# A change to a kernel

A Trainium2 kernel in raw Bass. Each change is traced through the code before it is run; then its result is given, and at the end why.

## The inputs

From the reference program:

~~~python
kernel_name = 'mk_flamingo_gated_d1_seqx_r4_48e99e'
~~~

The reference program's inputs, by name, type and shape:

~~~text
x: float32 [4, 1024, 256]
ctx_1024: float32 [4, 77, 256]
_lenS2: int32 [4]
g_xattn: float32 [1]
g_ffn: float32 [1]
L0_xattn_W: float32 [256, 256]
L0_xattn_b: float32 [256]
L0_ffn_router_w: float32 [8, 256]
L0_ffn_w_gate: float32 [8, 512, 256]
L0_ffn_w_up: float32 [8, 512, 256]
L0_ffn_w_down: float32 [8, 256, 512]
~~~

## The kernel

This version passes the check below. Parts that the changes do not touch are left out, as marked.

~~~python
import concourse.bass as bass
from concourse import mybir
from contextlib import ExitStack
F32 = mybir.dt.float32
F32R = mybir.dt.float32r
F16 = mybir.dt.float16
BF16 = mybir.dt.bfloat16
I32 = mybir.dt.int32
U32 = mybir.dt.uint32
ALU = mybir.AluOpType
ACT = mybir.ActivationFunctionType
AX = mybir.AxisListType
P = 128
BATCH, SEQ, D = 4, 1024, 256
CTX = 77
NE, HID, TOPK = 8, 512, 2
N = BATCH * SEQ
DC, HC = D // P, HID // P
G = 4
GROUPS = N // (G * P)
NT = N // P
QT = SEQ // P
KR = 96
RW = NE + 1
OW = D + RW
EPS = 1e-5
MASKED = -float(2 ** 100)
PT = 2 * P
PAIRS = (TOPK * N - NE) // PT + NE
LEAST = TOPK * N // PT
TILES = 2 * PAIRS
UNITS = TOPK * NT
CU = TOPK * G
CHUNK = 2 * CU
ROW = D + NE
CW = D
XR = 4
AHEAD = XR
DOWN = 2 * HID
HALVES, HW = DC, DOWN + HC // DC * D
PARTS = 4
PW = HALVES * HW // PARTS
HALF = HID // 2
DW = HC // DC * D
XS = 5
RANKS = G * NE
COUNTS, LIST = 2 * RANKS, P
def moe_flamingo(nc, x, xT, ctx_rows, ctxT, lens, g_x, g_f, w_rows, wT, b_row, b_col, router, weights, out):
    xn_rows = nc.dram_tensor("xn_rows", (N + P, ROW), F32, kind="Internal").ap()
    es = ExitStack()
    with es:
        def sb(name, shape, dt=F32, stack=es):
            return stack.enter_context(nc.sbuf_tensor(name, shape, dt))
        def pb(name, shape, stack):
            return stack.enter_context(nc.psum_tensor(name, shape, F32))
        def sem(name):
            return es.enter_context(nc.semaphore(name))
# ... lines 58 to 90 left out
        iota_p = sb("iota_p", [P, P], F16, a)
        iota_t = sb("iota_t", [P, TILES, CHUNK], F16, a)
        code = sb("code", [P, NT], F32, a)
        pad_row = sb("pad_row", [P, 1], F32, a)
# ... lines 95 to 115 left out
        mi = sb("mi", [P, G, NE], U32, a)
        oh = sb("oh", [P, GROUPS, TOPK, G, NE], BF16, a)
        picks = sb("picks", [P, GROUPS, G, NE], BF16, a)
        pairs = sb("pairs", [P, 2, NE], F32, a)
# ... lines 120 to 127 left out
        po = sb("po", [P, TOPK, G, NE], F32, a)
        rank = sb("rank", [P, UNITS], I32, a)
        low_i = sb("low_i", [P, CU], I32, a)
        low = sb("low", [P, UNITS], F32, a)
        high = sb("high", [P, UNITS], I32, a)
        starts = sb("starts", [P, UNITS, NE], BF16, a)
        first = sb("first", [P, UNITS], F32, a)
        col = sb("col", [P, UNITS], F16, a)
        sign = sb("sign", [P, TILES], F32, a)
        size = sb("size", [P, TILES], F32, a)
        none = sb("none", [P, TILES], F32, a)
        shift = sb("shift", [P, TILES], F32, a)
        J = sb("J", [1, PAIRS], F32, a)
        nti = sb("nti", [P, NE], I32, a)
        nts = sb("nts", [P, NE], I32, a)
        ntf = sb("ntf", [P, NE], F32, a)
        cum = sb("cum", [P, NE], F32, a)
        start = sb("start", [P, NE], BF16, a)
        one8 = sb("one8", [P, NE], F32, a)
        past = sb("past", [1, PAIRS, NE], F32, a)
        tex = sb("tex", [1, PAIRS], F32, a)
        xg = sb("xg", [P, XS * G, D], F32, a)
        pay = sb("pay", [P, 2, G, ROW], F32, a)
        at_low = sb("at_low", [P, UNITS, P], F16, a)
        at_tile = sb("at_tile", [P, UNITS // CHUNK, TILES, CHUNK], F16, a)
        S = pb("S", [P, 2, 512], a)
        ET = pb("ET", [P, 512], a)
        L = pb("L", [P, 512], a)
        O = pb("O", [P, G // 2, 512], a)
        M = pb("M", [P, 512], a)
        W = pb("W", [P, 512], a)
        a.close()
        xt = sb("xt", [P, 2 * XR, ROW])
        xtT = sb("xtT", [P, 2, 2, DC, PT], F32R)
        gu = sb("gu", [P, 2, 2, DC, 2, HALF], F32R)
        dn = sb("dn", [P, 2, 2, DC, DW], F32R)
        hid = sb("hid", [P, 2, 2, PT])
        hT = sb("hT", [P, 2, HC, PT], F32R)
        y = sb("y", [P, 2, 2, D])
        XT = pb("XT", [P, DC, PT], es)
        GT = pb("GT", [P, 2, 512], es)
        UP = pb("UP", [P, 2, 512], es)
        Y = pb("Y", [P, 2, 512], es)
# ... lines 171 to 192 left out
        dve_steps = sem("dve_steps")
# ... lines 194 to 215 left out
        carry_ready = sem("carry_ready")
        ranks_ready = sem("ranks_ready")
        rows_ready = sem("rows_ready")
        places_ready = sem("places_ready")
        low_ready = sem("low_ready")
        counts_ready = sem("counts_ready")
        tile_iota = sem("tile_iota")
        tile_hot = sem("tile_hot")
# ... lines 224 to 252 left out
        KEYS, GATES, ROUTER, VALUES = 16 * 2, 16 * 2, 16 * 2, 16 * 2
        def slot_of(g):
            return g % XS * G
        def rows(g, t):
            return xg[:, slot_of(g) + t]
        def gate_up_of(e, q):
            return raw[:, bass.ds(e, 1), :].rearrange("p e (h n) -> p (e h) n", h=HALVES)[:, :, 0:DOWN].rearrange(
                "p h (w n) -> p h w n", w=2)[:, :, :, q * HALF:(q + 1) * HALF]
        def down_of(e):
            return raw[:, bass.ds(e, 1), :].rearrange("p e (h n) -> p (e h) n", h=HALVES)[:, :, DOWN:HW]
        def each_pair(eng, turn):
            with eng.Fori(0, LEAST // XR) as i:
                carried = None
                for s in range(XR):
                    carried = turn(XR * i + s, s, i, carried)
            used = eng.value_load(pairs_used[:], min_val=LEAST, max_val=PAIRS)
            def rest(j, carried):
                if j < PAIRS:
                    with eng.If(used > j):
                        rest(j + 1, turn(j, j % XR, j // XR, carried, PAIRS - 1 - j))
            rest(LEAST, None)
            return used
        block = es.enter_context(nc.Block())
        @block.sync
        def _(sp):
# ... lines 278 to 281 left out
            def load_x(g):
                sp.dma_start(xg[:, slot_of(g):slot_of(g) + G], x_v[:, g * G:(g + 1) * G, :]
                             ).then_inc(x_loaded[g % 3], 16)
            def load_xT(g):
                sp.dma_start(xTg[:, g % 2], xT_v[:, :, g * G * P:(g + 1) * G * P]).then_inc(xT_loaded[g % 2], 16)
            def load_weights(e, parts):
                if 0 < e < 4 and parts[0] == 0:
                    sp.wait_ge(raw_loaded, 16 * PARTS * e)
                for part in parts:
                    sp.dma_start(raw[:, e, part * PW:(part + 1) * PW],
                                 weights[e].rearrange("p h n -> p (h n)")[:, part * PW:(part + 1) * PW]
                                 ).then_inc(raw_loaded, 16)
            def store_xn(g):
                sp.wait_ge(rows_ready, g + 1)
                sp.dma_start(xn_v[:, g * G:(g + 1) * G, :], pay[:, g % 2]).then_inc(xn_stored[g % 2], 16)
# ... lines 297 to 300 left out
            sp.sem_inc(y_ready, Y_READY0)
            sp.dma_start(kr[CTX:CTX + NE, :, :], router.unsqueeze(1).to_broadcast([NE, BATCH, D])
                         ).then_inc(keys_loaded, 16)
            sp.dma_start(kr[0:CTX, :, :], ctx_rows.rearrange("b k d -> k b d")).then_inc(keys_loaded, 16)
# ... lines 305 to 348 left out
            def rest(j):
                if j + AHEAD < PAIRS:
                    with sp.If(used > j):
                        sp.wait_ge(tile_loaded[(j + AHEAD) % XR], 32 * ((j + AHEAD) // XR + 1))
                        rest(j + 1)
# ... lines 354 to 357 left out
        def _(pool):
# ... lines 359 to 373 left out
            gp.memset(krT[:, :, :, CTX + NE:KR], 1.0)
            gp.memset(one8[:], 1.0)
            gp.memset(tri[:], 1.0)
            gp.memset(carry[:, 0], 0.0)
# ... lines 378 to 389 left out
            gp.dma_start(out[N:N + P, :], pad_tile[:, 0:D]).then_inc(y_added, Y_ADDED0)
            gp.iota(iota_t[:], [[1, TILES], [0, CHUNK]], base=0, channel_multiplier=0, **exact).then_inc(tile_iota, 1)
            pool.wait_ge(gates_ready, 1)
            done = [0]
            def step(ins):
                done[0] += 1
                ins.then_inc(pool_steps, 1)
                pool.wait_ge(pool_steps, done[0])
            def normed_rows(k):
                q = k % 2
                pool.wait_ge(bias2_ready, k + 1)
                if k >= 2:
                    pool.wait_ge(xn_stored[q], 16 * (k // 2))
                for t in range(G):
                    gp.tensor_scalar(pay[:, q, t, 0:D], rows(k, t), rstd2[:, q, t:t + 1], nmr2[:, q, t:t + 1],
                                     ALU.mult, ALU.add)
            def routed(k):
                q = k % 2
                pool.wait_ge(chosen, k + 1)
                gp.tensor_tensor(picks[:, k], oh[:, k, 0], oh[:, k, 1], ALU.add).then_inc(picks_ready, 1)
                pool.wait_ge(gap_exp_ready, k + 1)
                gp.tensor_scalar(ed1[:], ed[:, q], 1.0, None, ALU.add).then_inc(gap_sum_ready, 1)
                if k == GROUPS - 1:
                    return
                pool.wait_ge(picks_ready, k + 1)
                step(gp.tensor_tensor(pairs[:], picks[:, k, 0:2], picks[:, k, 2:4], ALU.add))
                step(gp.tensor_tensor(npicks[:], pairs[:, 0], pairs[:, 1], ALU.add))
                if k > 0:
                    pool.wait_ge(carry_ready, k)
                gp.tensor_tensor(carry[:, k + 1], carry[:, k], npicks[:], ALU.add).then_inc(carry_ready, 1)
            def weighed(k):
                q = k % 2
                both = [P, TOPK, G, NE]
                pool.wait_ge(share_ready, k + 1)
                step(gp.tensor_scalar(wk[:, 0], rw[:], gates[:, 1:2], None, ALU.mult))
                step(gp.tensor_tensor(wk[:, 1], wk[:, 0], ed[:, q], ALU.mult))
                step(gp.tensor_tensor(cw[:], oh[:, k], wk[:].unsqueeze(3).to_broadcast(both), ALU.mult))
                gp.tensor_tensor(pay[:, q, :, CW:ROW], cw[:, 0], cw[:, 1], ALU.add).then_inc(rows_ready, 1)
            for k in range(GROUPS):
                routed(k)
                normed_rows(k)
                weighed(k)
            def gather(j, t):
                s = j % XR
                if j >= XR:
                    pool.wait_ge(y_ready, 2 * (j - XR) + t + 1 + Y_READY0)
                gp.indirect_dma_start(out=xt[:, 2 * s + t, :], out_offset=None, in_=xn_rows,
                                      in_offset=bass.IndirectOffsetOnAxis(ap=idx[:, 2 * j + t:2 * j + t + 1], axis=0)
                                      ).then_inc(tile_loaded[s], 16)
            def add(j, t):
                pool.wait_ge(y_added, 16 * (2 * j + t) + Y_ADDED0)
                pool.wait_ge(y_ready, 2 * j + t + 1 + Y_READY0)
                gp.indirect_dma_start(
                    out=out, out_offset=bass.IndirectOffsetOnAxis(ap=idx[:, 2 * j + t:2 * j + t + 1], axis=0),
                    in_=y[:, j % 2, t, :], in_offset=None, compute_op=ALU.add).then_inc(y_added, 16)
            pool.wait_ge(idx_ready, 1)
            pool.wait_ge(pads_stored, 16)
# ... lines 447 to 453 left out
            for j in range(LEAST):
                for t in range(2):
                    add(j, t)
                    gather(j + AHEAD, t)
            used = pool.value_load(pairs_used[:], min_val=LEAST, max_val=PAIRS)
            def rest(j):
                if j < PAIRS:
                    with pool.If(used > j):
                        for t in range(2):
                            add(j, t)
                            if j + AHEAD < PAIRS:
                                gather(j + AHEAD, t)
                        rest(j + 1)
            rest(LEAST)
        @block.scalar
        def _(act):
            def load(dst, src, done):
                act.dma_start(dst, src).then_inc(done, 16)
            load(lens_i[:], lens.to_broadcast([G, BATCH]), lens_loaded)
            load(graw[:, 0:1], g_x.to_broadcast([P, 1]), gates_loaded)
            load(graw[:, 1:2], g_f.to_broadcast([P, 1]), gates_loaded)
            load(w_sb[:], w_rows.rearrange("(c p) d -> p c d", p=P), router_loaded)
            load(bcol[:], b_col, router_loaded)
            load(wT_sb[:, :, 0:D], wT.rearrange("(c p) d -> p c d", p=P), values_loaded)
            load(ctxT_sb[:], ctxT.rearrange("(c p) k -> p c k", p=P), values_loaded)
            load(brow[:], b_row.to_broadcast([CTX, D]), bias_loaded)
            act.wait_ge(gates_loaded, GATES)
            nc.scalar.activation(gates[:], graw[:], ACT.Tanh).then_inc(gates_ready, 1)
# ... lines 482 to 485 left out
            def sum_squares(g, tiles):
                act.wait_ge(x_loaded[g % 3], 16 * (g // 3 + 1))
                act.wait_ge(negmean_ready, g + 1)
                for t in tiles:
                    last = nc.scalar.activation(squares[:, t], rows(g, t), ACT.Square, bias=negmean[:, g % 2, t:t + 1],
                                                accum_out=ssq[:, g % 2, t:t + 1])
                if t == G - 1:
                    last.then_inc(ssq_ready, 1)
            def sum_squares2(k):
                act.wait_ge(negmean2_ready, k + 1)
                for t in range(G):
                    act.wait_ge(rows_added, k * G + t + 1)
                    last = nc.scalar.activation(squares2[:, t], rows(k, t), ACT.Square, bias=negmean2[:, k % 2, t:t + 1],
                                                accum_out=ssq[:, k % 2, G + t:G + t + 1])
                last.then_inc(ssq2_ready, 1)
            def inverse_sqrt(n):
                act.wait_ge(var_ready, n + 1)
                nc.scalar.activation(lnv[:], ve[:, n % 2], ACT.Ln).then_inc(ln_ready, 1)
                act.wait_ge(ln_ready, n + 1)
                nc.scalar.activation(rt0[:], lnv[:], ACT.Exp, scale=-0.5).then_inc(rsqrt_ready, 1)
            def exponentials(g):
                q = g % 2
                act.wait_ge(negmax_ready, g + 1)
                for t in range(G):
                    last = nc.scalar.activation(ex[:, q, t], S[:, q, t * KR:t * KR + CTX], ACT.Exp,
                                                bias=nb[:, q, t:t + 1], scale=rt[:, q, t:t + 1],
                                                accum_out=rs[:, q, t:t + 1])
                last.then_inc(exp_ready, 1)
            def copy_expT(g):
                act.wait_ge(expT_ready, g + 1)
                nc.scalar.copy(eT[:], ET[0:CTX, :]).then_inc(expT_copied, 1)
            def exp_gap(k):
                act.wait_ge(gap_ready, k + 1)
                nc.scalar.activation(ed[:, k % 2], dl[:], ACT.Exp, scale=float(D) ** 0.5).then_inc(gap_exp_ready, 1)
            every, front, back = range(G), range(G // 2), range(G // 2, G)
            sum_squares(0, every)
# ... lines 522 to 546 left out
            def weights_of(j):
                return act.value_load(pair_expert[0:1, bass.ds(j, 1)], min_val=0, max_val=NE - 1)
            def cut_gate_up(j, e, q):
                act.wait_ge(up_ready, 2 * j + q - 1)
                nc.scalar.copy(gu[:, 0, q], gate_up_of(e, q)).then_inc(gu_high[q], 1)
            def cut_down(j, e, b):
                act.wait_ge(down_ready, 2 * j - 2 + DOWN0)
                nc.scalar.copy(dn[:, 0, b], down_of(e)).then_inc(dn_high, 1)
            def tile_highs(j, b):
                act.wait_ge(xT_ready, j + 1)
                nc.scalar.copy(xtT[:, b, 0], XT[:]).then_inc(x_high, 1)
            def silu(j, q):
                act.wait_ge(gate_ready, 2 * j + q + 1)
                act.wait_ge(hid_low, 2 * j + q - 1 + LOW0)
                nc.scalar.activation(hid[:, q].rearrange("p h t -> p (h t)"), GT[:, q], ACT.Silu).then_inc(silu_ready, 1)
            def hid_highs(j, q):
                act.wait_ge(hid_ready, 2 * j + q + 1 + HID0)
                nc.scalar.copy(hT[:, 0, 2 * q:2 * q + 2], hid[:, q]).then_inc(hid_high, 1)
            def weigh(j, s, e):
                for t in range(2):
                    act.wait_ge(y_added, 32 * j + 16 * t - 48 + Y_ADDED0)
                    act.wait_ge(down_ready, 2 * j + t + 1 + DOWN0)
                    nc.scalar.mul(y[:, s % 2, t], Y[:, t, 0:D], xt[:, 2 * s + t, bass.ds(e + CW, 1)]).then_inc(y_ready, 1)
# ... lines 570 to 579 left out
            silu(0, 0)
            def turn(j, s, i, known=None, behind=2):
                e, e1 = known or (weights_of(j), weights_of(j + 1) if behind > 0 else None)
                e2 = None
                if behind > 0:
                    act.wait_ge(raw_loaded, 16 * PARTS * (e1 + 1))
# ... lines 586 to 597 left out
                weigh(j, s, e)
                return (e1, e2) if e2 is not None else None
            each_pair(act, turn)
        @block.vector
        def _(dve):
            v = nc.vector
            tt, ts, stt = v.tensor_tensor, v.tensor_scalar, v.scalar_tensor_tensor
            both = [P, TOPK, G, NE]
            def per_expert(a):
                return a.unsqueeze(2).to_broadcast([P, G, NE])
            v.memset(ve[:], 1.0).then_inc(setup_steps, 1)
            dve.wait_ge(lens_loaded, 16)
# ... lines 610 to 612 left out
            for b in range(BATCH):
                ts(krow[:, b], kpos[:].rearrange("p t k -> p (t k)"), lens_f[:, b:b + 1], MASKED, ALU.is_ge, ALU.mult)
                ts(qrow[:, b], qpos[:], lens_f[:, b:b + 1], None, ALU.is_ge).then_inc(masks_ready, 1)
            steps = [0]
            def mark(ins):
                steps[0] += 1
                ins.then_inc(dve_steps, 1)
                return steps[0]
            def after(step):
                dve.wait_ge(dve_steps, step)
# ... lines 623 to 628 left out
            after(averaged)
            ts(kr[:, 0], kr[:, 0], kmv[:, 0, 0:1], None, ALU.subtract).then_inc(keys_centred, 1)
            after(measured)
            for b in range(1, BATCH):
                averaged = mark(v.bn_aggr(kmv[:, b], kst[:, b]))
            after(averaged)
            for b in range(1, BATCH):
                ts(kr[:, b], kr[:, b], kmv[:, b, 0:1], None, ALU.subtract).then_inc(keys_centred, 1)
            dve.wait_ge(pool_consts, 4)
            def by_tile(g):
                return S[:, g % 2, 0:G * KR].rearrange("p (t k) -> p t k", t=G)
            def negated_means(g):
                dve.wait_ge(scores_ready, g + 1)
                ts(negmean[:, g % 2], by_tile(g)[:, :, CTX + NE], -1.0 / D, None, ALU.mult).then_inc(negmean_ready, 1)
            def maxima(g):
                return mark(v.tensor_reduce(mx[:, g % 2], by_tile(g)[:, :, 0:CTX], axis=AX.X, op=ALU.max))
            def router_part(g):
                return mark(v.tensor_copy(sr[:, g % 2], by_tile(g)[:, :, CTX:CTX + RW]))
            def first_variances(g):
                dve.wait_ge(ssq_ready, g + 1)
                ts(ve[:, g % 2, 0:G], ssq[:, g % 2, 0:G], float(D) * EPS, None, ALU.add).then_inc(var_ready, 1)
            def refine(n):
                q = n % 2
                dve.wait_ge(rsqrt_ready, n + 1)
                after(mark(stt(out=rt0v[:], in0=rt0[:], scalar=-0.5, in1=ve[:, q], op0=ALU.mult, op1=ALU.mult)))
                after(mark(tt(out=rt0c[:], in0=rt0v[:], in1=rt0[:], op=ALU.mult)))
                after(mark(stt(out=rt[:, q], in0=rt0c[:], scalar=1.5, in1=rt0[:], op0=ALU.add, op1=ALU.mult)))
            def negated_maxima(g):
                q = g % 2
                stt(out=nb[:, q], in0=mx[:, q], scalar=-1.0, in1=rt[:, q, 0:G],
                    op0=ALU.mult, op1=ALU.mult).then_inc(negmax_ready, 1)
            def reciprocal_sums(g):
                dve.wait_ge(exp_ready, g + 1)
                return mark(v.reciprocal(rg[:, g % 2], rs[:, g % 2]))
            def share(k):
                dve.wait_ge(gap_sum_ready, k + 1)
                v.reciprocal(rw[:], ed1[:]).then_inc(share_ready, 1)
            def own_ranks(k):
                dve.wait_ge(ranks_ready, k + 1)
                at = k % 2 * RANKS
                ranks = L[:, at:at + RANKS].rearrange("p (t e) -> p t e", t=G)
                return mark(tt(out=po[:], in0=oh[:, k], in1=ranks.unsqueeze(1).to_broadcast(both), op=ALU.mult))
            def unit_ranks(k, own):
                after(own)
                with nc.allow_low_precision(reason="whole numbers below 2**24, summed in float32"):
                    return mark(v.tensor_reduce(rank[:, k * CU:(k + 1) * CU].rearrange("p (c t) -> p c t", c=TOPK),
                                                po[:], axis=AX.X, op=ALU.add))
            def low_bits(k, ranked):
                after(ranked)
                return mark(v.tensor_single_scalar(low_i[:], rank[:, k * CU:(k + 1) * CU], P - 1, ALU.bitwise_and))
            def low_places(k, masked):
                after(masked)
                v.tensor_copy(low[:, k * CU:(k + 1) * CU], low_i[:]).then_inc(places_ready, 1)
            def at_lows(k, units):
                if k < 0:
                    return
                dve.wait_ge(places_ready, k + 1)
                for u in units:
                    n = k * G + u % G
                    last = ts(at_low[:, k * CU + u], iota_p[:], low[:, k * CU + u:k * CU + u + 1], code[:, n:n + 1],
                              ALU.is_equal, ALU.mult)
                if u == CU - 1:
                    last.then_inc(low_ready, 1)
            def values(b):
                dve.wait_ge(vw_ready, b + 1)
                stt(out=vw[:, b], in0=W[0:CTX, 0:OW], scalar=gates[0:CTX, 0:1], in1=bias[:],
                    op0=ALU.mult, op1=ALU.add).then_inc(vw_copied, 1)
            negated_means(0)
            router_part(0)
            reduced = maxima(0)
            for b, bank in enumerate((ET, O[:, 0], O[:, 1]), 1):
                dve.wait_ge(krT_ready, b + 1)
                v.tensor_copy(krT[:, b, :, 0:CTX + NE],
                              bank[:, 0:DC * KR].rearrange("p (c k) -> p c k", c=DC)[:, :, 0:CTX + NE]).then_inc(krT_copied, 1)
            first_variances(0)
            dve.wait_ge(gates_ready, 1)
            dve.wait_ge(bias_loaded, 16)
            ts(bias[:, 0:D], brow[:], gates[0:CTX, 0:1], None, ALU.mult)
            refine(0)
            after(reduced)
            negated_maxima(0)
            negated_means(1)
            router_part(1)
            reduced = maxima(1)
            dve.wait_ge(bias_ready, 1)
            after(mark(ts(bias[:, D:OW], M[0:CTX, 0:RW], gates[0:CTX, 0:1], None, ALU.mult)))
            values(0)
            inverted = reciprocal_sums(0)
            first_variances(1)
            values(1)
            refine(1)
            after(reduced)
            negated_maxima(1)
            for k in range(GROUPS):
                q, n = k % 2, k + 2
                more = n < GROUPS
                dve.wait_ge(attn_ready, k + 1)
                after(inverted)
                def add_rows(t):
                    return stt(out=rows(k, t), in0=O[:, t // 2, t % 2 * D:(t % 2 + 1) * D], scalar=rg[:, q, t:t + 1],
                               in1=rows(k, t), op0=ALU.mult, op1=ALU.add)
                scaled = mark(tt(out=lg0[:], in0=M[:, 0:G * RW].rearrange("p (t e) -> p t e", t=G),
                                 in1=rg[:, q].unsqueeze(2).to_broadcast([P, G, RW]), op=ALU.mult))
                add_rows(0).then_inc(rows_added, 1)
                after(scaled)
                summed = mark(tt(out=lg1[:], in0=lg0[:], in1=sr[:, q], op=ALU.add))
                add_rows(1).then_inc(rows_added, 1)
                after(summed)
                ts(negmean2[:, q], lg1[:, :, NE], -1.0 / D, None, ALU.mult).then_inc(negmean2_ready, 1)
                add_rows(2).then_inc(rows_added, 1)
                add_rows(3).then_inc(rows_added, 1)
                behind = k - 2
                at_lows(behind, range(0, 2))
                if k == 0:
                    negated_means(n)
                    reciprocal_sums(1)
                else:
                    share(k - 1)
                if n + 1 < GROUPS:
                    negated_means(n + 1)
                if more:
                    reduced = maxima(n)
                    router_part(n)
                if k > 0:
                    own = own_ranks(k - 1)
                    at_lows(behind, range(2, 3))
                    ranked = unit_ranks(k - 1, own)
                    at_lows(behind, range(3, 4))
                    masked = low_bits(k - 1, ranked)
                    at_lows(behind, range(4, 5))
                    low_places(k - 1, masked)
                dve.wait_ge(ssq2_ready, k + 1)
                if more:
                    dve.wait_ge(ssq_ready, n + 1)
                    ts(ve[:, q], ssq[:, q], float(D) * EPS, None, ALU.add).then_inc(var_ready, 1)
                else:
                    ts(ve[:, q, G:2 * G], ssq[:, q, G:2 * G], float(D) * EPS, None, ALU.add).then_inc(var_ready, 1)
                at_lows(behind, range(5, 8))
                refine(n)
                if more:
                    after(reduced)
                    negated_maxima(n)
                logits = mark(tt(out=lg[:], in0=lg1[:, :, 0:NE], in1=per_expert(rt[:, q, G:2 * G]), op=ALU.mult))
                root = mark(ts(rstd2[:, q], rt[:, q, G:2 * G], float(D) ** 0.5, None, ALU.mult))
                after(logits)
                for t in range(G):
                    last = v.max(m8[:, t], lg[:, t])
                largest = mark(last)
                after(root)
                tt(out=nmr2[:, q], in0=negmean2[:, q], in1=rstd2[:, q], op=ALU.mult).then_inc(bias2_ready, 1)
                after(largest)
                tt(out=dl[:], in0=m8[:, :, 1], in1=m8[:, :, 0], op=ALU.subtract).then_inc(gap_ready, 1)
                for t in range(G):
                    last = v.max_index(mi[:, t], m8[:, t], lg[:, t])
                after(mark(last))
                tt(out=oh[:, k], in0=iota_e[:].unsqueeze(1).unsqueeze(1).to_broadcast(both),
                   in1=mi[:, :, 0:TOPK].rearrange("p t e -> p e t").unsqueeze(3).to_broadcast(both),
                   op=ALU.is_equal).then_inc(chosen, 1)
                if more:
                    inverted = reciprocal_sums(n)
                elif k == GROUPS - 1:
                    at_lows(k - 1, range(CU))
                if k < 2:
                    values(k + 2)
            last_group = GROUPS - 1
            share(last_group)
            dve.wait_ge(chosen, GROUPS)
            ranked = unit_ranks(last_group, own_ranks(last_group))
            masked = low_bits(last_group, ranked)
            high_bits = mark(v.tensor_single_scalar(high[:], rank[:], P.bit_length() - 1, ALU.logical_shift_right))
            low_places(last_group, masked)
            dve.wait_ge(counts_ready, 1)
            counted = mark(ts(nti[:], L[:, COUNTS:COUNTS + NE], float(PT - 1), None, ALU.add))
            at_lows(last_group, range(0, 1))
            after(counted)
            counted = mark(ts(nts[:], nti[:], PT.bit_length() - 1, 1, ALU.logical_shift_right, ALU.logical_shift_left))
            at_lows(last_group, range(1, 2))
            after(counted)
            counted = mark(v.tensor_copy(ntf[:], nts[:]))
            at_lows(last_group, range(2, 3))
            after(counted)
            counted = mark(v.tensor_tensor_scan(cum[:], one8[:], ntf[:], 0.0, ALU.mult, ALU.add))
            at_lows(last_group, range(3, 4))
            after(counted)
            begun = mark(tt(out=start[:], in0=cum[:], in1=ntf[:], op=ALU.subtract))
            at_lows(last_group, range(4, 5))
            after(begun)
            begun = mark(tt(out=starts[:], in0=oh[:].rearrange("p g c t e -> p (g c t) e"),
                            in1=start[:].unsqueeze(1).to_broadcast([P, UNITS, NE]), op=ALU.mult))
            at_lows(last_group, range(5, 6))
            after(begun)
            begun = mark(v.tensor_reduce(first[:], starts[:], axis=AX.X, op=ALU.add))
            at_lows(last_group, range(6, 7))
            after(begun)
            after(high_bits)
            begun = mark(tt(out=col[:], in0=first[:], in1=high[:], op=ALU.add))
            at_lows(last_group, range(7, 8))
            after(begun)
            dve.wait_ge(tile_iota, 1)
            for c in range(UNITS // CHUNK):
                tt(out=at_tile[:, c], in0=iota_t[:],
                   in1=col[:, c * CHUNK:(c + 1) * CHUNK].unsqueeze(1).to_broadcast([P, TILES, CHUNK]),
                   op=ALU.is_equal).then_inc(tile_hot, 1)
            dve.wait_ge(list_ready, 1)
            listed = L[:, LIST:LIST + TILES]
            upper = mark(ts(sign[:], listed, 0.0, -2.0, ALU.is_lt, ALU.mult))
            empty = mark(ts(none[:], listed, 0.0, pad_row[:], ALU.is_equal, ALU.mult))
            after(upper)
            sized = mark(stt(out=size[:], in0=sign[:], scalar=1.0, in1=listed, op0=ALU.add, op1=ALU.mult))
            after(empty)
            shifted = mark(stt(out=shift[:], in0=sign[:], scalar=-float(N // 4), in1=none[:], op0=ALU.mult, op1=ALU.add))
            after(sized)
            after(shifted)
            stt(out=idx[:], in0=size[:], scalar=-1.0, in1=shift[:], op0=ALU.add, op1=ALU.add).then_inc(idx_ready, 1)
            after(mark(tt(out=past[:], in0=J[:].unsqueeze(2).to_broadcast([1, PAIRS, NE]),
                          in1=cum[0:1, :].unsqueeze(1).to_broadcast([1, PAIRS, NE]), op=ALU.is_ge)))
            after(mark(v.tensor_reduce(tex[:], past[:], axis=AX.X, op=ALU.add)))
            ts(pairs_used[:], cum[0:1, NE - 1:NE], 0.5, None, ALU.mult)
            ts(pair_expert[:], tex[:], float(NE - 1), None, ALU.min).then_inc(tables_ready, 1)
            dve.wait_ge(tables_ready, 1)
            def low_of(out, whole, high):
                return tt(out=out, in0=whole, in1=high.bitcast(F32), op=ALU.subtract)
            def weights_of(j):
                return dve.value_load(pair_expert[0:1, bass.ds(j, 1)], min_val=0, max_val=NE - 1)
            def cut_gate_up(j, e, q):
                dve.wait_ge(gu_high[q], j + 1)
                low_of(gu[:, 1, q], gate_up_of(e, q), gu[:, 0, q]).then_inc(gu_low[q], 1)
            def cut_down(j, e, b):
                dve.wait_ge(dn_high, j + 1)
                low_of(dn[:, 1, b], down_of(e), dn[:, 0, b]).then_inc(dn_low, 1)
            def tile_lows(j, b):
                dve.wait_ge(x_high, j + 1)
                low_of(xtT[:, b, 1], XT[:], xtT[:, b, 0]).then_inc(x_low, 1)
            def gate_up(j, q):
                dve.wait_ge(silu_ready, 2 * j + q + 1 + SILU0)
                dve.wait_ge(up_ready, 2 * j + q + 1)
                wide = hid[:, q].rearrange("p h t -> p (h t)")
                tt(out=wide, in0=wide, in1=UP[:, q], op=ALU.mult).then_inc(hid_ready, 1)
            def hid_lows(j, q):
                dve.wait_ge(hid_high, 2 * j + q + 1)
                low_of(hT[:, 1, 2 * q:2 * q + 2], hid[:, q], hT[:, 0, 2 * q:2 * q + 2]).then_inc(hid_low, 1)
            e = dve.value_load(pair_expert[0:1, 0:1], min_val=0, max_val=NE - 1)
            cut_gate_up(0, e, 0)
            tile_lows(0, 0)
            cut_gate_up(0, e, 1)
            tile_lows(1, 1)
            cut_down(0, e, 0)
            def turn(j, s, i, e=None, behind=2):
                gate_up(j, 0)
                if behind > 0:
                    e1 = weights_of(j + 1)
                    cut_gate_up(j + 1, e1, 0)
                hid_lows(j, 0)
                gate_up(j, 1)
                if behind > 1:
                    tile_lows(j + 2, s % 2)
                hid_lows(j, 1)
                if behind > 0:
                    cut_gate_up(j + 1, e1, 1)
                    cut_down(j + 1, e1, (s + 1) % 2)
            each_pair(dve, turn)
        @block.tensor
        def _(pe):
            mm = nc.tensor.matmul
            def keep_busy(count):
                for _ in range(count):
                    mm(W[:], ones[:], ones[:].unsqueeze(1).to_broadcast([P, G, P]), start=True, stop=True)
            pe.wait_ge(ones_ready, 1)
            keep_busy(20)
            pe.wait_ge(pool_consts, 2)
            def transpose_keys(b, bank):
                pe.wait_ge(keys_centred, b + 1)
                for c in range(DC):
                    last = nc.tensor.transpose(bank[:, c * KR:c * KR + CTX + NE], kr[:, b, c * P:(c + 1) * P],
                                               ident[0:CTX + NE, 0:CTX + NE])
                last.then_inc(krT_ready, 1)
            def scores(g):
                q, b = g % 2, g * G // QT
                pe.wait_ge(masks_ready, b + 1)
                pe.wait_ge(xT_loaded[q], 16 * (g // 2 + 1))
                if b > 0:
                    pe.wait_ge(krT_copied, b)
                if g >= 2:
                    pe.wait_ge(exp_ready, g - 1)
                at = g * G * P % SEQ // G
                mm(S[:, q, 0:G * KR], qrow[:, b, at:at + P], krow[:, b], start=True, stop=True)
                for t in range(G):
                    for c in range(DC):
                        last = mm(S[:, q, t * KR:(t + 1) * KR], xTg[:, q, c, t * P:(t + 1) * P], krT[:, b, c, :],
                                  start=False, stop=(c == DC - 1), skip_group_check=True)
                last.then_inc(scores_ready, 1)
            keep_busy(4)
            transpose_keys(0, M)
            keep_busy(3)
            pe.wait_ge(pool_consts, 3)
            pe.wait_ge(krT_first, 1)
            scores(0)
            for b, bank in enumerate((ET, O[:, 0], O[:, 1]), 1):
                transpose_keys(b, bank)
            pe.wait_ge(router_loaded, ROUTER)
            routerT = krT[:, 0, :, CTX:CTX + RW]
            for dc in range(DC):
                for c in range(DC):
                    last = mm(L[:, dc * RW:(dc + 1) * RW], w_sb[:, c, dc * P:(dc + 1) * P], routerT[:, c],
                              start=(c == 0), stop=(c == DC - 1))
            last.then_inc(wr_ready, 1)
            keep_busy(4)
            scores(1)
            for c in range(DC):
                last = mm(M[0:CTX, 0:RW], bcol[:, c:c + 1].to_broadcast([P, CTX]), routerT[:, c], start=(c == 0), stop=(c == DC - 1))
            last.then_inc(bias_ready, 1)
            pe.wait_ge(values_loaded, VALUES)
            pe.wait_ge(wr_copied, 1)
            def values(b):
                if b > 0:
                    pe.wait_ge(vw_copied, b)
                for c in range(DC):
                    last = mm(W[0:CTX, 0:OW], ctxT_sb[:, c, b * CTX:(b + 1) * CTX], wT_sb[:, c], start=(c == 0), stop=(c == DC - 1))
                last.then_inc(vw_ready, 1)
            values(0)
            pe.wait_ge(krT_copied, BATCH - 1)
            def transpose_exp(g):
                pe.wait_ge(exp_ready, g + 1)
                for t in range(G):
                    last = nc.tensor.transpose(ET[0:CTX, t * P:(t + 1) * P], ex[:, g % 2, t], ident[:])
                last.then_inc(expT_ready, 1)
            def attention(g):
                b = g * G // QT
                pe.wait_ge(expT_copied, g + 1)
                for t in range(G):
                    keys = eT[:, t * P:(t + 1) * P]
                    mm(M[:, t * RW:(t + 1) * RW], keys, vw[:, b, D:OW], start=True, stop=True)
                    last = mm(O[:, t // 2, t % 2 * D:(t % 2 + 1) * D], keys, vw[:, b, 0:D], start=True, stop=True)
                last.then_inc(attn_ready, 1)
            def ranks(k):
                pe.wait_ge(picks_ready, k + 1)
                at = k % 2 * RANKS
                to = L[:, at:at + RANKS].rearrange("p (t e) -> p t e", t=G)
                mm(to, ones[:], carry[:, k].unsqueeze(1).to_broadcast([P, G, NE]), start=True, stop=False)
                for t in range(G - 1):
                    mm(to[:, t + 1:G], ones[:], picks[:, k, t:t + 1].to_broadcast([P, G - 1 - t, NE]),
                       start=False, stop=False, skip_group_check=True)
                mm(to, tri[:], picks[:, k], start=False, stop=True).then_inc(ranks_ready, 1)
            transpose_exp(0)
            values(1)
            attention(0)
            scores(2)
            transpose_exp(1)
            scores(3)
            for k in range(GROUPS):
                if k > 0:
                    ranks(k - 1)
                if k + 1 < GROUPS:
                    pe.wait_ge(rows_added, (k + 1) * G)
                    attention(k + 1)
                if k < 2:
                    pe.wait_ge(vw_copied, k + 2)
                    keep_busy(10 if k == 0 else 5)
                    values(k + 2)
                elif k + 1 < GROUPS:
                    pe.wait_ge(vw_copied, BATCH)
                    keep_busy(5)
                if k + 2 < GROUPS:
                    transpose_exp(k + 2)
                if k + 4 < GROUPS:
                    scores(k + 4)
                    if k >= 2:
                        keep_busy(4)
                elif k + 1 < GROUPS:
                    keep_busy(13)
            keep_busy(22)
            pe.wait_ge(picks_ready, GROUPS)
            counts = L[:, COUNTS:COUNTS + NE]
            mm(counts, ones[:], carry[:, GROUPS - 1], start=True, stop=False)
            for t in range(G):
                last = mm(counts, ones[:], picks[:, GROUPS - 1, t], start=False, stop=(t == G - 1))
            last.then_inc(counts_ready, 1)
            ranks(GROUPS - 1)
            keep_busy(18)
            for u in range(UNITS):
                if u % CHUNK == 0:
                    pe.wait_ge(tile_hot, u // CHUNK + 1)
                if u % CU == 0:
                    pe.wait_ge(low_ready, u // CU + 1)
                last = mm(L[:, LIST:LIST + TILES], at_low[:, u], at_tile[:, u // CHUNK, :, u % CHUNK], start=(u == 0), stop=(u == UNITS - 1))
            last.then_inc(list_ready, 1)
            keep_busy(22)
            def transpose_pair(j, s, i):
                pe.wait_ge(tile_loaded[s], 32 * (i + 1))
                pe.wait_ge(x_low, j)
                for t in range(2):
                    for c in range(DC):
                        last = nc.tensor.transpose(XT[:, c, t * P:(t + 1) * P], xt[:, 2 * s + t, c * P:(c + 1) * P], ident[:])
                last.then_inc(xT_ready, 1)
            HI_LO = ((0, 0), (0, 1), (1, 0))
            def first_layer(bank, b, q, w):
                for h in range(2):
                    for c in range(DC):
                        for n, (px, pw) in enumerate(HI_LO):
                            last = mm(bank[:, h * PT:(h + 1) * PT], gu[:, pw, q, c, w, h * P:(h + 1) * P], xtT[:, b, px, c],
                                      start=(c == 0 and n == 0), stop=(c == DC - 1 and n == 2))
                return last
            def gate(j, b, q):
                pe.wait_ge(gu_low[q], j + 1)
                pe.wait_ge(silu_ready, 2 * j + q - 1 + SILU0)
                first_layer(GT[:, q], b, q, 0).then_inc(gate_ready, 1)
            def up(j, b, q):
                pe.wait_ge(hid_ready, 2 * j + q - 1 + HID0)
                first_layer(UP[:, q], b, q, 1).then_inc(up_ready, 1)
            def down(j, b):
                pe.wait_ge(dn_low, j + 1)
                pe.wait_ge(y_ready, 2 * j + Y_READY0)
                for q in range(2):
                    pe.wait_ge(hid_low, 2 * j + q + 1 + LOW0)
                    for t in range(2):
                        for c in range(2):
                            for px, pw in HI_LO:
                                last = mm(Y[:, t, 0:D], hT[:, px, 2 * q + c, t * P:(t + 1) * P],
                                          dn[:, pw, b, q, c * D:(c + 1) * D],
                                          start=(q == 0 and c == 0 and px == 0 and pw == 0),
                                          stop=(q == 1 and c == 1 and px == 1))
                        if q == 1:
                            last.then_inc(down_ready, 1)
            pe.wait_ge(tile_loaded[0], 32)
            for t in range(2):
                for c in range(DC):
                    last = nc.tensor.transpose(XT[:, c, t * P:(t + 1) * P], xt[:, t, c * P:(c + 1) * P], ident[:])
            last.then_inc(xT_ready, 1)
            pe.wait_ge(x_low, 1)
            gate(0, 0, 0)
            up(0, 0, 0)
            transpose_pair(1, 1, 0)
            def turn(j, s, i, none=None, behind=2):
                b = s % 2
                gate(j, b, 1)
                up(j, b, 1)
                if behind > 1:
                    transpose_pair(j + 2, (s + 2) % XR, i + (s + 2) // XR)
                if behind > 0:
                    pe.wait_ge(x_low, j + 2)
                    gate(j + 1, 1 - b, 0)
                down(j, b)
                if behind > 0:
                    up(j + 1, 1 - b, 0)
            each_pair(pe, turn)
def kernel(x, ctx_1024, _lenS2, g_xattn, g_ffn, L0_xattn_W, L0_xattn_b, L0_ffn_router_w, L0_ffn_w_gate,
           L0_ffn_w_up, L0_ffn_w_down):
    import numpy as np
    import concourse.bacc as bacc
    from concourse.bass_utils import run_bass_kernel_spmd
    rows = np.asarray(x).reshape(N, D)
    ctx = np.asarray(ctx_1024)
    W = np.asarray(L0_xattn_W)
    b = np.asarray(L0_xattn_b)
    def by_chunk(w):
        e, rows_, cols = w.shape
        return w.reshape(e, rows_ // P, P, cols).transpose(0, 2, 1, 3)
    gate, up, down = (by_chunk(np.asarray(w).transpose(0, 2, 1)) for w in (L0_ffn_w_gate, L0_ffn_w_up, L0_ffn_w_down))
    weights = np.concatenate([np.stack([gate, up], axis=3).reshape(NE, P, HALVES, DOWN),
                              down.reshape(NE, P, HALVES, HW - DOWN)], axis=3)
    laid_out = {
        "x": rows, "xT": rows.T,
        "ctx_rows": ctx, "ctxT": ctx.reshape(BATCH * CTX, D).T,
        "lens": np.asarray(_lenS2).reshape(1, BATCH),
        "g_x": np.asarray(g_xattn).reshape(1, 1), "g_f": np.asarray(g_ffn).reshape(1, 1),
        "w_rows": W, "wT": W.T, "b_row": b.reshape(1, D), "b_col": b.reshape(DC, P).T,
        "router": np.asarray(L0_ffn_router_w), "weights": weights,
    }
    nc = bacc.Bacc("TRN2", target_bir_lowering=False, num_devices=1, dynamic_dma_scratch_size=4096)
    arrays, args = {}, []
    for name, a in laid_out.items():
        a = np.ascontiguousarray(a)
        arrays[f"in_{name}"] = a
        args.append(nc.dram_tensor(f"in_{name}", a.shape, mybir.dt.from_np(a.dtype), kind="ExternalInput").ap())
    args.append(nc.dram_tensor("out_rows", (N + P, D), F32, kind="ExternalOutput").ap())
    moe_flamingo(nc, *args)
    r = run_bass_kernel_spmd(nc, [arrays], core_ids=[0])
    return r.results[0]["out_rows"][:N].reshape(BATCH, SEQ, D)
~~~

## The check

Each version is built for the chip and then run in the instruction-level simulator with its race detector on. The run must end, and the outputs must be finite and agree with the reference within bounds. A version can fail by a data race, a semaphore race, a deadlock, NaN or inf, wrong values, a read of memory that it has not written, or a refusal by the build. The simulator fills memory that was never written with NaN and refuses most reads of bytes that still belong to an earlier tile.

## Change 1, to the kernel above

~~~diff
--- before.py
+++ after.py
@@ -786,46 +786,44 @@
                    op=ALU.is_equal).then_inc(chosen, 1)
                 if more:
                     inverted = reciprocal_sums(n)
-                elif k == GROUPS - 1:
-                    at_lows(k - 1, range(CU))
                 if k < 2:
                     values(k + 2)
             last_group = GROUPS - 1
+            at_lows(last_group - 1, range(0, 4))
             share(last_group)
+            dve.wait_ge(counts_ready, 1)
+            dve.wait_ge(ranks_ready, GROUPS)
+            counted = mark(ts(nti[:], L[:, COUNTS:COUNTS + NE], float(PT - 1), None, ALU.add))
+            at_lows(last_group - 1, range(4, 5))
+            after(counted)
+            counted = mark(ts(nts[:], nti[:], PT.bit_length() - 1, 1, ALU.logical_shift_right, ALU.logical_shift_left))
+            at_lows(last_group - 1, range(5, 6))
+            after(counted)
+            counted = mark(v.tensor_copy(ntf[:], nts[:]))
+            at_lows(last_group - 1, range(6, 7))
+            after(counted)
+            counted = mark(v.tensor_tensor_scan(cum[:], one8[:], ntf[:], 0.0, ALU.mult, ALU.add))
+            at_lows(last_group - 1, range(7, 8))
+            after(counted)
+            begun = mark(tt(out=start[:], in0=cum[:], in1=ntf[:], op=ALU.subtract))
             dve.wait_ge(chosen, GROUPS)
-            ranked = unit_ranks(last_group, own_ranks(last_group))
+            own = own_ranks(last_group)
+            after(begun)
+            begun = mark(tt(out=starts[:], in0=oh[:].rearrange("p g c t e -> p (g c t) e"),
+                            in1=start[:].unsqueeze(1).to_broadcast([P, UNITS, NE]), op=ALU.mult))
+            ranked = unit_ranks(last_group, own)
+            after(begun)
+            begun = mark(v.tensor_reduce(first[:], starts[:], axis=AX.X, op=ALU.add))
             masked = low_bits(last_group, ranked)
             high_bits = mark(v.tensor_single_scalar(high[:], rank[:], P.bit_length() - 1, ALU.logical_shift_right))
             low_places(last_group, masked)
-            dve.wait_ge(counts_ready, 1)
-            counted = mark(ts(nti[:], L[:, COUNTS:COUNTS + NE], float(PT - 1), None, ALU.add))
-            at_lows(last_group, range(0, 1))
-            after(counted)
-            counted = mark(ts(nts[:], nti[:], PT.bit_length() - 1, 1, ALU.logical_shift_right, ALU.logical_shift_left))
-            at_lows(last_group, range(1, 2))
-            after(counted)
-            counted = mark(v.tensor_copy(ntf[:], nts[:]))
-            at_lows(last_group, range(2, 3))
-            after(counted)
-            counted = mark(v.tensor_tensor_scan(cum[:], one8[:], ntf[:], 0.0, ALU.mult, ALU.add))
-            at_lows(last_group, range(3, 4))
-            after(counted)
-            begun = mark(tt(out=start[:], in0=cum[:], in1=ntf[:], op=ALU.subtract))
-            at_lows(last_group, range(4, 5))
-            after(begun)
-            begun = mark(tt(out=starts[:], in0=oh[:].rearrange("p g c t e -> p (g c t) e"),
-                            in1=start[:].unsqueeze(1).to_broadcast([P, UNITS, NE]), op=ALU.mult))
-            at_lows(last_group, range(5, 6))
-            after(begun)
-            begun = mark(v.tensor_reduce(first[:], starts[:], axis=AX.X, op=ALU.add))
-            at_lows(last_group, range(6, 7))
             after(begun)
             after(high_bits)
-            begun = mark(tt(out=col[:], in0=first[:], in1=high[:], op=ALU.add))
-            at_lows(last_group, range(7, 8))
-            after(begun)
+            after(mark(tt(out=col[:], in0=first[:], in1=high[:], op=ALU.add)))
             dve.wait_ge(tile_iota, 1)
             for c in range(UNITS // CHUNK):
+                if c == UNITS // CHUNK - 1:
+                    at_lows(last_group, range(CU))
                 tt(out=at_tile[:, c], in0=iota_t[:],
                    in1=col[:, c * CHUNK:(c + 1) * CHUNK].unsqueeze(1).to_broadcast([P, TILES, CHUNK]),
                    op=ALU.is_equal).then_inc(tile_hot, 1)
@@ -1012,7 +1010,7 @@
                     pe.wait_ge(low_ready, u // CU + 1)
                 last = mm(L[:, LIST:LIST + TILES], at_low[:, u], at_tile[:, u // CHUNK, :, u % CHUNK], start=(u == 0), stop=(u == UNITS - 1))
             last.then_inc(list_ready, 1)
-            keep_busy(22)
+            keep_busy(34)
             def transpose_pair(j, s, i):
                 pe.wait_ge(tile_loaded[s], 32 * (i + 1))
                 pe.wait_ge(x_low, j)
@@ -1054,6 +1052,7 @@
                 for c in range(DC):
                     last = nc.tensor.transpose(XT[:, c, t * P:(t + 1) * P], xt[:, t, c * P:(c + 1) * P], ident[:])
             last.then_inc(xT_ready, 1)
+            keep_busy(6)
             pe.wait_ge(x_low, 1)
             gate(0, 0, 0)
             up(0, 0, 0)
~~~

### Trace

1. The diff by hunk:
 - DVE, end of the group loop: `elif k == GROUPS - 1: at_lows(k - 1, range(CU))` goes. It touches `at_low` units 48..55 and `low_ready`.
 - DVE tail: `at_lows(6, ...)` is split around a counts chain (`nti`, `nts`, `ntf`, `cum`, `start`) that now comes before `own_ranks(7)`. A new `dve.wait_ge(ranks_ready, GROUPS)` precedes the read of `L[:, 64:72]`.
 - `starts` and `first` are interleaved with `unit_ranks(7)`, `low_bits(7)`, `high`, `low_places(7)`; the filler between `col` and its wait goes.
 - `at_lows(7, range(CU))` moves inside the `at_tile` loop at `c == 3`.
 - PE: `keep_busy(22)` becomes 34; a new `keep_busy(6)` follows the first `xT_ready` increment (reads `ones`, writes `W`).

2. Constants: GROUPS 8, UNITS 64, CU 8, CHUNK 16, so the loop over c has 4 trips. PAIRS = 8184 // 256 + 8 = 39, TILES 78. In bank `L`: ranks at 0:64, counts at 64:72, list at 128:206. All three share one PSUM bank.

3. Does the earlier counts read collide with PE in bank `L`? PE issues counts (`counts_ready`), then `ranks(7)` into L[32:64], then `keep_busy(18)` into `W`, then the list matmuls. The old code read counts after `own_ranks`, which held `ranks_ready` >= 8. The new code waits on `counts_ready` 1 and `ranks_ready` 8 before `ts(nti[:], L[...])`. `ranks_ready` is on the last rank matmul, and the Trainium skill's PSUM page has an increment on the matmul fire at its completion. PE's next write to `L` needs `tile_hot` >= 1, incremented by the c = 0 `at_tile`. Before that op DVE has waited on the marks of `nti` and of `own_ranks` (`after(counted)`, and `after(own)` in `unit_ranks`). Both `L` reads are complete, so the added wait closes this.

4. Can the counts matmul meet the DVE read in `own_ranks(6)`? PE waits for `picks_ready` 8. Pool gives that after `chosen` 8, which DVE issues after `own_ranks(6)` in trip k = 7 and after the wait on its mark. Ordered.

5. Is there a cycle in the moved waits? `counts_ready` needs `picks_ready` 8, from Pool's `routed(7)`, from `chosen` 8, which DVE has already issued. `ranks(7)` needs the same. Pool's `gap_sum_ready` 8 for `share(7)` needs `gap_exp_ready` 8 from ACT, from `gap_ready` 8, also already issued. None of these needs `low_ready` 7 or `places_ready` 8. No cycle is created.

6. Dependent DVE operands. `nti` to `nts` to `ntf` to `cum` to `start`: each has `after(...)` on the producer's mark. `starts` reads `oh` of all groups after `chosen` 8, and `start` after `after(begun)`. That step is lower than the mark of `own`, but it is `start`'s own number, so the wait is exact. `unit_ranks` waits on `own`. The next `after(begun)` names the `starts` mark, and `first` follows.
 `low_bits` waits on `ranked`; `high_bits` comes after that wait, so `rank` is complete. `low_places` waits on `masked`. Then `after(begun)` names `first`, `after(high_bits)` names `high`, and `col` is wrapped in `after(mark(...))`. Every `at_tile` reads a finished `col`.

7. Are the `mark` values still matched? `mark` returns a running number on one in-order engine, and each variable is reassigned only after its wait, or holds the value meant. `begun` goes from `start` (n), past `own` (n+1), to `starts` (n+2); `ranked` is n+3 and `first` n+4. The waits n, n+1, n+2, n+3, n+4 name the right producers.

8. `at_lows(6, ...)` covers 0..3, 4, 5, 6, 7: all eight units once. `places_ready` 7 came from `low_places(6)` in trip k = 7. Only u = 7 increments `low_ready`, to 7. `at_lows(7)` waits for `places_ready` 8, and its last unit gives 8. At the first trips, `at_lows(0)` still runs in k = 2 through `behind`; k = 7 handles group 5. Each group is written once and the count is intact.

9. PE's list loop: u = 0 waits `tile_hot` 1 and `low_ready` 1; u = 16 needs 2 and 3; u = 48 needs `tile_hot` 4 and `low_ready` 7; u = 56 needs `low_ready` 8. DVE issues `at_lows(7)` before the c = 3 tile, neither waiting on PE's list result. `at_low` units 56..63 are disjoint from what PE may be reading at u < 48. No race or stall.

10. Is scratch overwritten while still read? `low_i` is rewritten by `low_bits(7)` after `low_places(6)`, whose completion `places_ready` 7 proved in `at_lows(6)`. `po` is rewritten after `unit_ranks(6)`, whose mark `low_bits(6)` waited on. `rw` is rewritten in `share(7)` after `gap_sum_ready` 8, which follows Pool's stepped read in `weighed(6)`. Closed.

11. The new `keep_busy(6)`: which bank is `W`? S, ET, L, O, M, W take 2+1+1+2+1+1 = 8 banks. After `a.close()`, XT, GT, UP, Y take 1+2+2+2 = 7. In allocation order these reuse banks 0..6, leaving `W`'s bank 7 alone. DVE's reads of `W` in `values` ended before PE's `vw_copied` 4 wait. The bank is clean, as for the 34.

12. Does `ones` still hold its bytes there? Its allocation is in the lines left out. If it lay in `a` under `xtT`, ACT's `tile_highs(0)` after `xT_ready` 1 would race with the six matmuls. Printed evidence: `keep_busy(22)` already reads `ones` after `list_ready`, while Pool's gathers into `xt` can start from `idx_ready`, so it is not under `xt`. The results in `W` are never read, so only an overlap matters. `ident`, a constant of the same kind, must be permanent because phase two reads it. Nothing printed places `ones` in the reused region; this stays the residual doubt.

13. Tail readers: `cum` is also read by `past` and `pairs_used`, and its mark was waited on. `one8` comes under `pool_consts` 4. Operand shapes and dtypes of the moved ops are unchanged.

14. Weighing: the reordered DVE chain keeps every producer wait, the semaphore totals are equal, and the riskiest access, the early read of `L[:, 64:72]`, is closed by `dve.wait_ge(ranks_ready, GROUPS)`. The one open item is the home of `ones` for the late `keep_busy(6)`. The forecast is that the version passes.

Verdict before the run: it passes the check (chance of passing: 85 in 100).

### Result

The version passed the check. It also gave the right result on a Trainium2 chip.

## Why change 1 passed

A near version failed with a data race:

~~~text
PsumBankConflict: PSUM bank conflict (core 0): DVE READ(L) and the earlier PE WRITE(L) both use PSUM bank 3, partitions 0-31, and nothing orders them: the earlier instruction is PE instruction #375 and engine DVE is only synchronized with PE instructions through #370.
Prior Instruction I-4090 :  PE Matmult out=[dt.float32@L_set+32:[[512, 128], [1, 32]]] in=[dt.bfloat16@picks_set+224:[[256, 128], [1, 32]], dt.bfloat16@tri_set:[[128, 128], [1, 128]]] start_tensor_calc=False stop_tensor_calc=True tile_size=(128, 128) tile_position=(0, 0)  update:S[ranks_ready]++1
[cut]
~~~

From that version to this one:

~~~diff
--- before.py
+++ after.py
@@ -793,4 +793,5 @@
             share(last_group)
             dve.wait_ge(counts_ready, 1)
+            dve.wait_ge(ranks_ready, GROUPS)
             counted = mark(ts(nti[:], L[:, COUNTS:COUNTS + NE], float(PT - 1), None, ALU.add))
             at_lows(last_group - 1, range(4, 5))
~~~

The easiest place to break was PSUM bank 3, which `L` fills. The change moves `ts(nti[:], L[:, COUNTS:COUNTS + NE], ...)` ahead of `own_ranks(last_group)`. PE increments `counts_ready` on the last counts matmul and then issues the five matmuls of `ranks(GROUPS - 1)` into columns 32 to 63 of the same bank. `counts_ready` covers only the counts. The line that keeps the read safe is `dve.wait_ge(ranks_ready, GROUPS)`: its increment sits on the last rank matmul.

The near version lacks just that line. Its message names the write at `L_set+32` that updates `ranks_ready`, PE #375, with DVE synchronized only through #370. The gap of five is the carry matmul, three `picks` matmuls and the `tri` matmul. The DVE reader is likely the `nti` op, the first `L` read after `counts_ready`. Columns 64 to 71 and 32 to 63 are disjoint, but the PSUM page of the Trainium skill sets the conflict per bank and 32-partition quadrant, as the message does.

In the kernel before the change, `own_ranks(last_group)` stood earlier and carried the `ranks_ready` wait. Afterwards PE writes `L` only past `tile_hot` 1, which DVE raises after both reads are complete. The near version on a chip: not run.

The trace in hindsight. The forecast was right. Step 3 decided it: it found that the old order held `ranks_ready` at 8 before the counts read, and that the added wait restores this. Recounted: 39 pairs, 78 tiles, list columns 128 to 205, and the chain of marks in step 7 all agree with the code; the message's bank 3 agrees with step 11's allocation order. Step 12 rested on the left-out allocation of `ones`, and step 13's "under `pool_consts` 4" on left-out increments. The passing run shows no conflict from `keep_busy(6)` and no unordered use of `one8`, so it settles both doubts for the simulator; the separate chip run gave the right result.

To carry over. When a PSUM read is moved ahead of another read in the same bank, list the waits that the other read carried, and check that the moved read still waits for every matmul already issued into that bank and quadrant, even at other columns.
